# A change to a kernel

A Trainium2 kernel in raw Bass. Each change is traced through the code before it is run; then its result is given, and at the end why.

## The inputs

From the reference program:

~~~python
kernel_name = 'mk_sandwich_d1_jaxref_r8_bdc7f3'
_drawn_inputs = setup_inputs
def setup_inputs(seed: int=0):
    np.random.seed(seed)
    _w = jnp.asarray
    def _L0_attn_setup():
        import jax, jax.numpy as jnp
        import numpy as np
        B, T, C = (64, 32, 128)
        N_HEAD, HEAD_SIZE, KV_RANK = (16, 64, 128)
        BLOCK_SIZE = 32
        key = jax.random.key(seed)
        ks = jax.random.split(key, 5)
        HD = N_HEAD * HEAD_SIZE
        def init(k, shape):
            fan_in = shape[0]
            bound = 1.0 / np.sqrt(fan_in)
            return jax.random.uniform(k, shape, jnp.float32, -bound, bound)
        return {'x': jax.random.normal(ks[0], (B, T, C), jnp.float32), 'w_kv_down': init(ks[1], (C, KV_RANK)), 'w_kv_up': init(ks[2], (KV_RANK, 2 * HD)), 'w_q': init(ks[3], (C, HD)), 'w_out': init(ks[4], (HD, C))}
    _L0_attn_in = _L0_attn_setup()
    def _L0_ffn_setup():
        import jax, jax.numpy as jnp
        import numpy as np
        B, S, D, F, E = (1, 128, 128, 512, 8)
        EPS = 1e-05
        def _sublayer(xs, g, b, W1e, b1e, W2e, b2e):
            mu = jnp.mean(xs, axis=-1, keepdims=True)
            var = jnp.mean(jnp.square(xs - mu), axis=-1, keepdims=True)
            h = (xs - mu) * jax.lax.rsqrt(var + EPS) * g + b
            return xs + jax.nn.relu(h @ W1e.T + b1e) @ W2e.T + b2e
        key = jax.random.key(seed)
        ks = jax.random.split(key, 4)
        x = jax.random.normal(ks[0], (B, S, D), jnp.float32)
        centroids = jax.random.normal(ks[1], (E, D), jnp.float32) * 0.1
        gamma = jnp.ones((E, D), jnp.float32)
        beta = jnp.zeros((E, D), jnp.float32)
        W1 = jax.random.normal(ks[2], (E, F, D), jnp.float32) * 0.02
        b1 = jnp.zeros((E, F), jnp.float32)
        W2 = jax.random.normal(ks[3], (E, D, F), jnp.float32) * 0.02
        b2 = jnp.zeros((E, D), jnp.float32)
        return {'x': x, 'centroids': centroids, 'gamma': gamma, 'beta': beta, 'W1': W1, 'b1': b1, 'W2': W2, 'b2': b2}
    _L0_ffn_in = _L0_ffn_setup()
    _d = {'L0_attn_x': _L0_attn_in['x'], 'L0_attn_w_kv_down': _L0_attn_in['w_kv_down'], 'L0_attn_w_kv_up': _L0_attn_in['w_kv_up'], 'L0_attn_w_q': _L0_attn_in['w_q'], 'L0_attn_w_out': _L0_attn_in['w_out'], 'L0_ffn_centroids': _L0_ffn_in['centroids'], 'L0_ffn_gamma': _L0_ffn_in['gamma'], 'L0_ffn_beta': _L0_ffn_in['beta'], 'L0_ffn_W1': _L0_ffn_in['W1'], 'L0_ffn_b1': _L0_ffn_in['b1'], 'L0_ffn_W2': _L0_ffn_in['W2'], 'L0_ffn_b2': _L0_ffn_in['b2']}
    _x0 = _d['L0_attn_x']
    _d['L0_attn_x'] = jax.random.normal(jax.random.fold_in(jax.random.key(seed), 1), (32, 256, 128), dtype=_x0.dtype)
    del _x0
    return _d
def setup_inputs(seed=0):
    import zlib
    import numpy as np
    out = dict(_drawn_inputs(seed))
    spreads = {'L0_ffn_gamma': (1.0, 0.6),
     'L0_ffn_beta': (0.0, 2.0),
     'L0_ffn_b1': (0.0, 0.755),
     'L0_ffn_b2': (0.0, 0.1)}
    factors = {}
    for name, (base, spread) in spreads.items():
        noise = np.random.default_rng([zlib.crc32(name.encode()), seed]).standard_normal(out[name].shape)
        drawn = base * np.exp(spread * noise) if base else spread * noise
        out[name] = jnp.asarray(drawn.astype(out[name].dtype))
    for name, factor in factors.items():
        out[name] = (out[name] * factor).astype(out[name].dtype)
    return out
~~~

## The kernel

This version passes the check below. Parts that the changes do not touch are left out, as marked.

~~~python
from contextlib import ExitStack
import concourse.bass as bass
from concourse import mybir
ALU = mybir.AluOpType
ACT = mybir.ActivationFunctionType
AX = mybir.AxisListType
F32 = mybir.dt.float32
F32R = mybir.dt.float32r
BF16 = mybir.dt.bfloat16
U32 = mybir.dt.uint32
I32 = mybir.dt.int32
# ... lines 12 to 23 stand in the diff
    ntok, C = x.shape
    T = 256
    NB = ntok // T
    HD = wup.shape[1] // 2
    D = 64
    NH = HD // D
    E = cent_t.shape[1]
    FB = ffn_w.shape[2] // (2 * P)
    PAIRS = NH // 2
    SLOTS = 2 * PAIRS
    ITERS = NB // 2
# ... lines 35 to 41 stand in the diff
        def sb(name, shape, dt=F32):
            return ctx.enter_context(nc.sbuf_tensor(name, shape, dt))
# ... lines 44 to 47 left out
        psT = ps("psT", [P, 2, T])
# ... lines 49 to 59 left out
        gam = sb("gam", [P, E])
        bet = sb("bet", [P, E])
        wx = sb("wx", [P, E, 2 * FB * P + FB + 1])
        B1, W2 = FB * P, FB * P + FB
        ident = sb("ident", [P, P])
        mask = sb("mask", [P, 384])
        before = sb("before", [P, P], BF16)
        onesb = sb("onesb", [P, P], BF16)
        neg_half = sb("neg_half", [P, 2])
        eps_t = sb("eps_t", [P, 2])
# ... lines 70 to 72 left out
        xres = sb("xres", [P, 2, 2, P])
# ... lines 74 to 82 left out
        t_hi = sb("t_hi", [P, 2, 2, T], F32R)
        t_lo = sb("t_lo", [P, 2, 2, T], F32R)
        nmax = sb("nmax", [P, 4, 2, 2])
        rsum = sb("rsum", [P, 4, 2, 2])
# ... lines 87 to 94 stand in the diff
        st2 = sb("st2", [P, 2, 6])
        mv2 = sb("mv2", [P, 2, 2])
# ... lines 97 to 107 stand in the diff
        first = sb("first", [P, 2])
# ... lines 109 to 118 left out
        kv_t = sb("kv_t", [P, 2, HD // P, P])
        names = """w_loaded qo_loaded ffnw_loaded consts_ready kv_done kv_copied ab_done ab_hi_done ab_split
            bias_done bias_added weights_ready
            x_loaded xr_loaded st1_done mv1_done ve1_done rs1_done xn_ready xk_hi_done xn_tr xt_hi_done x_split xk_split
# ... lines 123 to 133 stand in the diff
        cnti = sb("cnti", [P, 2, E], I32)
# ... lines 135 to 138 left out
        tixi = sb("tixi", [P, TILES], I32)
        past = sb("past", [P, TILES, E])
        pastn = sb("pastn", [P, TILES, E])
        texp = sb("texp", [P, TILES])
# ... lines 143 to 170 stand in the diff
        psH = psS[:].rearrange("p b (j t) -> p (b j) t", j=2)
        psN, psY, psO = psU, psT, psZ
# ... lines 173 to 178 stand in the diff
                m0 = eng.snap(it * FU)
# ... lines 180 to 187 stand in the diff
                row = eng.value_load(ends[0:1, e:e + 1], min_val=0, max_val=(e + 1) * REGION - PAD)
                eng.dma_start(rows[bass.ds(row, PAD), :].rearrange("(t p) c -> p t c", p=P),
                              padr[:]).then_inc(S["pad_stored"], 16)
        def ffn_sp(sp):
            sp.wait_ge(S["table_ready"], 1)
            def slot(m0, n0, s, live):
                if not live(0):
                    return
                if live(FU):
# ... lines 197 to 202 stand in the diff
                             ).then_inc(f_loaded[s], 16)
            ffn_phases(sp, slot)
        def ffn_pe(pe):
            mm = nc.tensor.matmul
# ... lines 207 to 280 stand in the diff
            k = [0]
            def link(ins):
                k[0] += 1
                ins.then_inc(S["table_steps"], 1)
                dve.wait_ge(S["table_steps"], k[0])
            dve.wait_ge(S["dest_ready"], NB)
# ... lines 287 to 300 left out
            link(v.tensor_reduce(tpre[:], pastn[:], AX.X, ALU.add))
            link(v.tensor_tensor(trow[:, 0, :], tix[:], tpre[:], ALU.subtract))
            link(v.tensor_scalar(trow[:, 1, :], trow[:, 0, :], float(T), None, ALU.mult))
            link(v.scalar_tensor_tensor(trow[:, 2, :], texp[:], float(REGION), trow[:, 1, :], ALU.mult, ALU.add))
# ... lines 305 to 392 stand in the diff
            if not isinstance(value, int):
                eng.compute_val(value)
            eng.wait_ge(S["x_loaded"], 16)
            eng.wait_ge(what, value)
# ... lines 397 to 399 left out
        def phases(eng, slot):
            for s in range(SLOTS):
                slot(0, 0, s, lambda lag: s >= lag, lambda d: s // PAIRS >= d)
            if ITERS > 2:
                with hinted_loop(eng, 1, ITERS - 1) as it:
                    g0 = eng.snap(it * SLOTS)
# ... lines 406 to 414 left out
        def _(sp):
# ... lines 416 to 421 left out
            for dst_, src in ((wq_s[:], wq_t), (wo_s[:], wo)):
                sp.dma_start(dst_, src).then_inc(S["qo_loaded"], 16)
            for dst_, src in ((cent[:], cent_t), (gam[:], gamma_t), (bet[:], beta_t),
                              (wx[:, 0:E // 2], ffn_w[:, 0:E // 2]), (wx[:, E // 2:], ffn_w[:, E // 2:])):
                sp.dma_start(dst_, src).then_inc(S["ffnw_loaded"], 16)
            sp.wait_ge(S["x_loaded"], 16)
            load_x(xin, 1, 1, S["x_loaded"])
            def slot(g0, b0, s, live, live_b):
                r, db = s % PAIRS, s // PAIRS
                if r == 0 and live_b(-2):
                    sp.wait_ge(S["xn_ready"], b0 + db + 1)
                    sp.wait_ge(S["x_loaded"], 16 * (b0 + db + 2))
                    load_x(xin, db, b0 + db + 2, S["x_loaded"])
                if r == 3 and live_b(1):
# ... lines 436 to 441 stand in the diff
            FFN["sp"](sp)
        @block.tensor
        def _(pe):
            mm = nc.tensor.matmul
# ... lines 446 to 485 left out
            def slot(g0, b0, s, live, live_b):
# ... lines 487 to 588 left out
        def _(act):
            cp = lambda o, i: nc.scalar.activation(o, i, ACT.Copy)
# ... lines 591 to 600 left out
            def xt_top(par):
                cp(xt_hi[:, par, :], psM[:, 0:T]).then_inc(S["xt_hi_done"], 1)
            act.wait_ge(S["xn_tr"], 1)
            xt_top(0)
            def slot(g0, b0, s, live, live_b):
                r, db = s % PAIRS, s // PAIRS
                def exps(q, lag):
                    pb = (s - lag) % 4
                    a, z = QCOLS[q]
                    act.wait_ge(S["nmax_ready"], 2 * (g0 + s - lag) + 1 + q)
                    for h in range(2):
                        last = nc.scalar.activation(prob[:, pb, h, a:z], nscore[:, (s - lag) % 2, h, a:z], ACT.Exp,
# ... lines 613 to 618 stand in the diff
                        act.wait_ge(S["s_ready"], 2 * PAIRS * (b0 + db))
                    xt_top((db + 1) % 2)
                if r == 4 and live_b(2):
                    act.wait_ge(S["f_tr"], b0 + db - 1)
                    cp(ft[:], psM[:, 0:T]).then_inc(S["ft_ready"], 1)
                if r == 6 and live_b(1):
                    act.wait_ge(S["u_done"], PAIRS * (b0 + db))
# ... lines 626 to 639 stand in the diff
                        act.wait_ge(S["s_ready"], 2 * (g0 + s - 1))
                    cp(t_hi[:, s % 2], psT[:]).then_inc(S["t_hi_done"], 1)
                if live(4):
                    act.wait_ge(S["pt_ready"], g0 + s - 3)
                    if live(6):
                        act.wait_ge(S["z_ready"], g0 + s - 5)
                    cp(p_hi[:, s % 2], psP[:, :, 0:384]).then_inc(S["p_hi_done"], 1)
# ... lines 647 to 661 left out
        def _(dve):
            v = nc.vector
            def stats(src, st, st_done):
                for t in range(2):
                    last = v.bn_stats(st[:, t, :], src(t))
                last.then_inc(st_done, 1)
# ... lines 668 to 672 left out
            def normalise(dst_, src, mv, rs, done):
                for t in range(2):
                    last = v.tensor_scalar(dst_(t), src(t), mv[:, t, 0:1], rs(t), ALU.subtract, ALU.mult)
                last.then_inc(done, 1)
# ... lines 677 to 696 left out
            def slot(g0, b0, s, live, live_b):
                misc_early(g0, b0, s, live, live_b)
                route(b0, s, live_b, 0)
                if live(0):
                    dve.wait_ge(S["t_hi_done"], g0 + s + 1)
                    v.tensor_tensor(t_lo[:, s % 2], psT[:], t_hi[:, s % 2].bitcast(F32),
                                    ALU.subtract).then_inc(S["t_split"], 1)
                route(b0, s, live_b, 1)
                if setup_slot(s, live):
                    matrices_rest(2 * s + 2)
                    matrices_rest(2 * s + 3)
                def score_max(q):
                    p1, n1 = (s - 1) % 4, (s - 1) % 2
                    a, z = QCOLS[q]
                    wait_apart(dve, S["s_ready"], 2 * (g0 + s - 1) + 1 + q)
                    for h in range(2):
                        last = v.tensor_tensor_reduce(nscore[:, n1, h, a:z], psQ[q][:, h, :], mask[:, a:z],
                                                      -1.0, -MASKED, ALU.add, ALU.min, nmax[:, p1, h, q:q + 1])
                    last.then_inc(S["nmax_ready"], 1)
                if live(1):
                    score_max(0)
                route(b0, s, live_b, 2)
                if live(4):
                    dve.wait_ge(S["p_hi_done"], g0 + s - 3)
                    v.tensor_tensor(p_lo[:, s % 2], psP[:, :, 0:384], p_hi[:, s % 2].bitcast(F32),
                                    ALU.subtract).then_inc(S["p_split"], 1)
                route(b0, s, live_b, 3)
                if live(1):
                    score_max(1)
                route(b0, s, live_b, 4)
                if live(2):
                    p2 = (s - 2) % 4
                    dve.wait_ge(S["probs_ready"], 2 * (g0 + s - 1))
                    v.reciprocal(rinv[:, p2].rearrange("p h q -> p (h q)"),
                                 rsum[:, p2].rearrange("p h q -> p (h q)")).then_inc(S["rinv_ready"], 1)
                misc_late(g0, b0, s, live, live_b)
                if live(5):
                    dve.wait_ge(S["z_hi_done"], g0 + s - 4)
                    v.tensor_tensor(z_lo[:, (s - 5) % 2], psZ[:], z_hi[:, (s - 5) % 2].bitcast(F32),
                                    ALU.subtract).then_inc(S["z_split"], 1)
            def route(b0, s, live_b, k):
                r, db = s % PAIRS, s // PAIRS
                if r not in (5, 6) or not live_b(2):
                    return
# ... lines 741 to 751 stand in the diff
                            last = v.scalar_tensor_tensor(hitr[:, t, :], scv[:, t, :], best[:, t:t + 1], rev_e[:],
                                                          ALU.is_ge, ALU.mult)
                        last.then_inc(S["argmax_steps"], 1)
                    elif k == 2:
                        dve.wait_ge(S["argmax_steps"], 3 * n + 2)
                        v.tensor_reduce(first[:], hitr[:], AX.X, ALU.max).then_inc(S["argmax_steps"], 1)
                    elif k == 3:
                        dve.wait_ge(S["argmax_steps"], 3 * n + 3)
# ... lines 760 to 762 left out
                else:
                    if k == 4 and db == 0 and not live_b(0):
                        dve.wait_ge(S["dest_steps"], 3 * n + 3)
                        v.tensor_copy(ends[:], base[:, 1 - db, :]).then_inc(S["ends_ready"], 1)
                    if k == 0:
                        dve.wait_ge(S["ranked"], n + 1)
                        v.tensor_tensor(dsv, scv, base[:, db, :].unsqueeze(1).broadcast_to([P, 2, E]), ALU.add)
                        v.tensor_tensor(base[:, 1 - db, :], psM[:, 2 * E:3 * E], base[:, db, :],
                                        ALU.add).then_inc(S["dest_steps"], 1)
                    elif k == 1:
                        dve.wait_ge(S["dest_steps"], 3 * n + 1)
                        v.tensor_tensor(dsel[:], dsv, oh[:], ALU.mult).then_inc(S["dest_steps"], 1)
                    elif k == 2:
                        dve.wait_ge(S["dest_steps"], 3 * n + 2)
                        v.tensor_reduce(dstf[:], dsel[:], AX.X, ALU.add).then_inc(S["dest_steps"], 1)
                    elif k == 3:
                        dve.wait_ge(S["dest_steps"], 3 * n + 3)
# ... lines 780 to 789 stand in the diff
                if r == 2 and live_b(-1):
                    prep_turned((db + 1) % 2, b0 + db + 2)
                if r == 3 and live_b(-2):
# ... lines 793 to 802 stand in the diff
                    dve.wait_ge(S["a_tr"], b0 + db)
                    stats(lambda t: psM[:, t * P:(t + 1) * P], st2, S["st2_done"])
            def misc_late(g0, b0, s, live, live_b):
                r, db = s % PAIRS, s // PAIRS
# ... lines 807 to 813 left out
                    aggregate(st1, mv1, S["st1_done"], S["mv1_done"], 2)
# ... lines 815 to 821 stand in the diff
                    aggregate(st2, mv2, S["st2_done"], S["mv2_done"], b0 + db)
            dve.wait_ge(S["consts_ready"], 1)
            phases(dve, slot)
            FFN["dve"](dve)
        @block.gpsimd
        def _(pool):
            g = nc.gpsimd
            def inv_sqrt(dst_, ve, src, mv_done, ve_done, done, n):
                pool.wait_ge(mv_done, n)
                g.tensor_tensor(ve[:], src, eps_t[:], ALU.add).then_inc(ve_done, 1)
                pool.wait_ge(ve_done, n)
                g.tensor_tensor(dst_, ve[:], neg_half[:], ALU.pow).then_inc(done, 1)
# ... lines 834 to 841 left out
            def step(ins):
                nst[0] += 1
                ins.then_inc(steps, 1)
                pool.wait_ge(steps, nst[0])
# ... lines 846 to 858 left out
            step(g.iota(iota_i[:], [[REGION, E]], base=0, channel_multiplier=0))
            step(g.tensor_copy(base[:, 0, :], iota_i[:]))
            step(g.tensor_copy(regb[:], iota_i[:]))
# ... lines 862 to 867 stand in the diff
            pool.wait_ge(S["pads_ready"], 1)
            pool.dma_start(rows[E * REGION:E * REGION + T, :].rearrange("(t p) c -> p t c", p=P),
                           padr[:, 0:2]).then_inc(S["rows_written"], 16)
            prep_split(0, 1)
            def normalise(dst_, src, mv, rs, done):
                for t in range(2):
                    last = g.tensor_scalar(dst_(t), src(t), mv[:, t, 0:1], rs(t), ALU.subtract, ALU.mult)
                last.then_inc(done, 1)
# ... lines 876 to 882 left out
            def slot(g0, b0, s, live, live_b):
                r, db = s % PAIRS, s // PAIRS
# ... lines 885 to 924 stand in the diff
                    if live_b(1):
                        wait_apart(pool, S["z_ready"], PAIRS * (b0 + db))
                    prep_split((db + 1) % 2, b0 + db + 2)
                if r == 6 and live_b(-2):
                    prep_norm(db, b0 + db + 3)
# ... lines 930 to 939 stand in the diff
           L0_ffn_gamma, L0_ffn_beta, L0_ffn_W1, L0_ffn_b1, L0_ffn_W2, L0_ffn_b2):
# ... lines 941 to 944 left out
    C = shape[-1]
    HD = L0_attn_w_q.shape[1]
    E, F, _ = L0_ffn_W1.shape
# ... lines 948 to 971 left out
~~~

## The check

Each version is built for the chip and then run in the instruction-level simulator with its race detector on. The run must end, and the outputs must be finite and agree with the reference within bounds. A version can fail by a data race, a semaphore race, a deadlock, NaN or inf, wrong values, a read of memory that it has not written, or a refusal by the build. The simulator fills memory that was never written with NaN and refuses most reads of bytes that still belong to an earlier tile.

## Change 1, to the kernel above

~~~diff
--- before.py
+++ after.py
@@ -12,12 +12,10 @@
 P = 128
 EPS = 1e-5
 MASKED = -3.0e38
-C_RSTD = 128
-C_SHIFT = 129
-C_RSTD2 = 130
-C_SCORE = 131
-C_ID = 132
-ROW = 136
+C_GAIN = 128
+C_EPS = 129
+C_ID = 130
+ROW = 132
 NOWHERE = 1 << 20
 QCOLS = ((0, P), (P, 3 * P))
 def block_kernel(nc, x, wd_t, wup, wq_t, wo, cent_t, gamma_t, beta_t, ffn_w, out):
@@ -35,7 +33,6 @@
     PAD = 2 * T
     REGION = ntok + T
     TILES = ntok // T + E - 1
-    TILES += -TILES % 8
     assert C == P and PAIRS == 8 and NB % 2 == 0 and ITERS >= 2
     rows = nc.dram_tensor("routed_rows", [E * REGION + T, ROW], F32, kind="Internal").ap()
     with ExitStack() as ctx:
@@ -87,8 +84,8 @@
         rinv = sb("rinv", [P, 4, 2, 2])
         nscore = sb("nscore", [P, 2, 2, 384])
         prob = sb("prob", [P, 4, 2, 384])
-        p_hi = sb("p_hi", [P, 2, 2, 384], F32R)
-        p_lo = sb("p_lo", [P, 2, 2, 384], F32R)
+        p_both = sb("p_both", [P, 2, 2, 2, 384], F32R)
+        p_hi, p_lo = p_both[:, 0], p_both[:, 1]
         z_hi = sb("z_hi", [P, 2, 2, T], F32R)
         z_lo = sb("z_lo", [P, 2, 2, T], F32R)
         at = sb("at", [P, T])
@@ -97,11 +94,19 @@
         ve2 = sb("ve2", [P, 2])
         rs2 = sb("rs2", [P, 2])
         an = sb("an", [P, 2, P])
+        x1 = sb("x1", [P, 2, 2, P])
         pay = sb("pay", [P, 2, 2, ROW])
         st3 = sb("st3", [P, 2, 6])
         mv3 = sb("mv3", [P, 2, 2])
         ve3 = sb("ve3", [P, 2])
+        rs3 = sb("rs3", [P, 2])
         w3 = sb("w3", [P, 3, 2])
+        rstd2 = sb("rstd2", [P, 2])
+        sq2 = sb("sq2", [P, 2])
+        best = sb("best", [P, 2])
+        ea = sb("ea", [P, 2])
+        ea1 = sb("ea1", [P, 2])
+        alpha = sb("alpha", [P, 2])
         fn = sb("fn", [P, 2, P])
         ft = sb("ft", [P, T])
         hitr = sb("hitr", [P, 2, E])
@@ -123,11 +128,9 @@
             t_ready t_hi_done t_split s_ready nmax_ready probs_ready rinv_ready norm_ready pt_ready p_hi_done p_split
             z_ready z_hi_done z_split u_done u_copied a_tr st2_done mv2_done ve2_done rs2_done a_norm x1_ready
             st3_done mv3_done r3_steps f_ready f_tr ft_ready scored argmax_steps onehot_ready ranked dest_steps
-            dest_ready rows_written"""
+            dest_ready rows_written x1_stored nn_stored exp_done alpha_steps gain_steps gain_ready"""
         S = {n: sem(n) for n in names.split()}
         FU = 8
-        W1W = FB * P + FB
-        WW = W1W + FB * P + 1
         regb = sb("regb", [P, E])
         padr = sb("padr", [P, PAD // P, ROW])
         cnt = sb("cnt", [P, E])
@@ -143,28 +146,30 @@
         tpre = sb("tpre", [P, TILES])
         trow = sb("trow", [P, 3, TILES])
         table = sb("table", [P, TILES, 2], I32)
-        fin = sb("fin", [P, FU, 2, ROW])
-        ff = sb("ff", [P, FU, 2, P])
-        nn = sb("nn", [P, 2, P])
-        nt = sb("nt", [P, 2, T])
-        wst = sb("wst", [P, 4, WW])
-        assert 2 * HD == 2 * FB * T
+        late = prob[:].rearrange("p a h k -> p (a h k)")
+        FIN = FU * 2 * ROW
+        fin = late[:, 0:FIN].rearrange("p (f t c) -> p f t c", f=FU, t=2)
+        gg = late[:, FIN:FIN + 4 * P].rearrange("p (b t c) -> p b t c", b=2, t=2)
+        nt_hi = sb("nt_hi", [P, 2, T], F32R)
+        nt_lo = sb("nt_lo", [P, 2, T], F32R)
+        w1 = sb("w1", [P, E, 2, FB * P], F32R)
+        w1st = p_both[:].rearrange("p m b h k -> p (m b h k)")[:, 0:4 * FB * P].rearrange(
+            "p (b m f) -> p b m f", b=2, m=2)
+        w2st = kv_t[:].rearrange("p (b m) j c -> p b (m j c)", b=2).rearrange("p b (m f) -> p (b m) f", m=2)
+        biases = sb("biases", [P, E, FB + 1])
+        bst = sb("bst", [P, 4, FB + 1])
+        assert 2 * HD == 2 * FB * T and HD // P == 2 * FB
         hid = wup_s[:].rearrange("p (b j t) -> p b j t", b=2, j=FB)
         yt = sb("yt", [P, T])
-        ea = sb("ea", [P, FU, 2])
-        ea1 = sb("ea1", [P, 2])
-        alpha = sb("alpha", [P, FU, 2])
-        gg = sb("gg", [P, 2, 2, P])
         gst = sb("gst", [P, 2, 6])
         carry = sb("carry", [P, 1])
         gmv = sb("gmv", [P, 2, 2, 2])
         gve = sb("gve", [P, 2])
         grs = sb("grs", [P, 2, 2])
-        on = sb("on", [P, 2, P])
-        res = sb("res", [P, 2, 2, P])
-        for n in """pads_ready pad_stored ends_ready table_steps table_ready wst_ready exp_done nt_ready
-            relu_a relu_d ff_done nn_ready n_tr h_done yt_done yt_ready y_tr alpha_steps g_steps gmv_ready gve_done
-            grs_ready on_ready res_ready""".split():
+        on = sb("on", [P, 2, 2, P])
+        for n in """pads_ready pad_stored ends_ready table_steps table_ready w1_hi_done w1_split w1st_ready w2st_ready
+            nt_hi_done nt_ready relu_a relu_d n_tr h_done yt_done yt_ready y_tr g_steps gmv_ready gve_done
+            grs_ready on_ready""".split():
             S[n] = sem(n)
         f_loaded = [sem(f"f_loaded{i}") for i in range(FU)]
         stored = [sem(f"stored{i}") for i in range(FU)]
@@ -173,6 +178,7 @@
         def hinted_loop(eng, first, end):
             return nc.Fori(first, end, engines=bass.OrderedEngineSet([eng.engine]), hint_back_edge=True)
         def ffn_phases(eng, slot):
+            rest = TILES % FU
             for s in range(FU):
                 slot(0, 0, s, lambda lag: s >= lag)
             with hinted_loop(eng, 1, TILES // FU) as it:
@@ -180,8 +186,11 @@
                 n0 = eng.snap(it * 16)
                 for s in range(FU):
                     slot(m0, n0, s, lambda lag: True)
-            for s in range(5):
-                slot(TILES, TILES // FU * 16, s, lambda lag: s < lag)
+            n = TILES // FU
+            for s in range(FU):
+                slot(n * FU, n * 16, s, lambda lag: s - lag < rest)
+            for s in range(rest + 6 - FU):
+                slot((n + 1) * FU, (n + 1) * 16, s, lambda lag: s + FU - lag < rest)
         def pad(eng, experts):
             eng.wait_ge(S["ends_ready"], 1)
             for e in experts:
@@ -197,6 +206,7 @@
                     sp.wait_ge(stored[s], n0 + n0)
                 row = sp.value_load(table[0:1, bass.ds(m0 + s, 1), 0], min_val=0, max_val=E * REGION)
                 if s == 0 and not live(FU):
+                    sp.wait_ge(S["z_ready"], PAIRS * NB)
                     sp.wait_ge(S["rows_written"], 16 + 32 * NB)
                     sp.wait_ge(S["pad_stored"], 16 * E)
                 sp.dma_start(fin[:, s], rows[bass.ds(row, T), :].rearrange("(t p) c -> p t c", p=P)
@@ -207,74 +217,78 @@
             def slot(m0, n0, s, live):
                 if live(1):
                     pe.wait_ge(S["nt_ready"], m0 + s)
-                    pe.wait_ge(S["wst_ready"], m0 + s)
+                    pe.wait_ge(S["w1st_ready"], m0 + s)
                     if live(2):
                         pe.wait_ge(S["relu_a"], m0 + s - 1)
                         pe.wait_ge(S["relu_d"], m0 + s - 1)
+                    b = (s - 1) % 2
                     for j in range(FB):
-                        last = mm(psH[:, j, :], wst[:, (s - 1) % 4, j * P:(j + 1) * P], nt[:, (s - 1) % 2, :],
-                                  start=True, stop=True)
+                        for n, (m, nt) in enumerate(((1, nt_hi), (0, nt_lo), (0, nt_hi))):
+                            last = mm(psH[:, j, :], w1st[:, b, m, j * P:(j + 1) * P], nt[:, b, :],
+                                      start=(n == 0), stop=(n == 2))
                     last.then_inc(S["h_done"], 1)
                 if live(3):
                     pe.wait_ge(S["yt_ready"], m0 + s - 2)
                     if live(4):
-                        pe.wait_ge(S["g_steps"], 2 * (m0 + s - 3))
+                        pe.wait_ge(S["g_steps"], 2 * (m0 + s - 3) - 1)
                     for t in range(2):
                         last = nc.tensor.transpose(psO[:, t, 0:P], yt[:, t * P:(t + 1) * P], ident[:])
                     last.then_inc(S["y_tr"], 1)
                 if live(0):
-                    pe.wait_ge(S["nn_ready"], m0 + s + 1)
+                    pe.wait_ge(f_loaded[s], n0 + 16)
                     if live(1):
                         pe.wait_ge(S["nt_ready"], m0 + s)
                     for t in range(2):
-                        last = nc.tensor.transpose(psN[:, t * P:(t + 1) * P], nn[:, t, :], ident[:])
+                        last = nc.tensor.transpose(psN[:, t * P:(t + 1) * P], fin[:, s, t, 0:P], ident[:])
                     last.then_inc(S["n_tr"], 1)
                 if live(2):
                     pe.wait_ge(S["relu_a"], m0 + s - 1)
                     pe.wait_ge(S["relu_d"], m0 + s - 1)
+                    pe.wait_ge(S["w2st_ready"], m0 + s - 1)
                     if live(3):
                         pe.wait_ge(S["yt_ready"], m0 + s - 2)
                     for j in range(FB):
-                        a = W1W + j * P
-                        last = mm(psY[:, 0, :], wst[:, (s - 2) % 4, a:a + P], hid[:, s % 2, j, :],
+                        last = mm(psY[:, 0, :], w2st[:, (s - 2) % 4, j * P:(j + 1) * P], hid[:, s % 2, j, :],
                                   start=(j == 0), stop=(j == FB - 1))
                     last.then_inc(S["yt_done"], 1)
             ffn_phases(pe, slot)
         def ffn_act(act):
             act.wait_ge(S["table_ready"], 1)
             act.wait_ge(S["bias_added"], 1)
-            act.wait_ge(S["weights_ready"], 1)
+            act.wait_ge(S["w1_split"], E)
+            act.wait_ge(S["z_ready"], PAIRS * NB)
             def slot(m0, n0, s, live):
+                if live(3):
+                    act.wait_ge(S["yt_done"], m0 + s - 2)
+                    if live(4):
+                        act.wait_ge(S["y_tr"], m0 + s - 3)
+                    nc.scalar.activation(yt[:], psY[:, 0, :], ACT.Identity,
+                                         bias=bst[:, (s - 3) % 4, FB:FB + 1]).then_inc(S["yt_ready"], 1)
                 if live(0):
-                    if live(4):
-                        act.wait_ge(S["yt_done"], m0 + s - 3)
-                        act.wait_ge(S["yt_ready"], m0 + s - 3)
-                        act.wait_ge(S["relu_d"], m0 + s - 3)
                     e = act.value_load(table[0:1, bass.ds(m0 + s, 1), 1], min_val=0, max_val=E - 1)
-                    nc.scalar.activation(wst[:, s % 4, :], wx[:, bass.ds(e, 1), :].rearrange("p a c -> p (a c)"),
-                                         ACT.Copy).then_inc(S["wst_ready"], 1)
-                    act.wait_ge(f_loaded[s], n0 + 16)
-                    nc.scalar.activation(ea[:, s, :], fin[:, s, :, C_SCORE], ACT.Exp,
-                                         scale=-1.0).then_inc(S["exp_done"], 1)
-                    act.wait_ge(S["n_tr"], m0 + s + 1)
                     if live(2):
                         act.wait_ge(S["h_done"], m0 + s - 1)
-                    nc.scalar.activation(nt[:, s % 2, :], psN[:, 0:T], ACT.Copy).then_inc(S["nt_ready"], 1)
+                    nc.scalar.activation(w1st[:, s % 2].rearrange("p m f -> p (m f)"),
+                                         w1[:, bass.ds(e, 1)].rearrange("p a m f -> p (a m f)"),
+                                         ACT.Copy).then_inc(S["w1st_ready"], 1)
                 if live(1):
                     act.wait_ge(S["h_done"], m0 + s)
                     if live(3):
                         act.wait_ge(S["yt_done"], m0 + s - 2)
-                    w = wst[:, (s - 1) % 4, :]
                     for j in range(2):
                         last = nc.scalar.activation(hid[:, (s - 1) % 2, j, :], psH[:, j, :], ACT.Relu,
-                                                    bias=w[:, FB * P + j:FB * P + j + 1])
+                                                    bias=bst[:, (s - 1) % 4, j:j + 1])
                     last.then_inc(S["relu_a"], 1)
-                if live(2):
-                    act.wait_ge(S["yt_done"], m0 + s - 1)
-                    if live(3):
-                        act.wait_ge(S["y_tr"], m0 + s - 2)
-                    nc.scalar.activation(yt[:], psY[:, 0, :], ACT.Identity,
-                                         bias=wst[:, (s - 2) % 4, WW - 1:WW]).then_inc(S["yt_ready"], 1)
+                if live(0):
+                    act.wait_ge(S["n_tr"], m0 + s + 1)
+                    cp = lambda o, i: nc.scalar.activation(o, i, ACT.Copy)
+                    cp(nt_hi[:, s % 2, :], psN[:, 0:T]).then_inc(S["nt_hi_done"], 1)
+                    if live(4):
+                        act.wait_ge(S["yt_done"], m0 + s - 3)
+                        act.wait_ge(S["relu_d"], m0 + s - 3)
+                    cp(w2st[:, s % 4, :], wx[:, bass.ds(e, 1), W2:W2 + FB * P].rearrange("p a c -> p (a c)"))
+                    cp(bst[:, s % 4, :], biases[:, bass.ds(e, 1), :].rearrange("p a c -> p (a c)")
+                       ).then_inc(S["w2st_ready"], 1)
             ffn_phases(act, slot)
         def ffn_dve(dve):
             v = nc.vector
@@ -305,88 +319,67 @@
             v.tensor_scalar(table[:, :, 0], trow[:, 2, :], float(E * REGION), None, ALU.min)
             v.tensor_scalar(table[:, :, 1], texp[:], float(E - 1), None, ALU.min).then_inc(S["table_ready"], 1)
             def slot(m0, n0, s, live):
-                if live(0):
-                    dve.wait_ge(f_loaded[s], n0 + 16)
-                    for t in range(2):
-                        last = v.tensor_scalar(ff[:, s, t, :], fin[:, s, t, 0:P], fin[:, s, t, C_RSTD:C_RSTD + 1],
-                                               fin[:, s, t, C_SHIFT:C_SHIFT + 1], ALU.mult, ALU.add)
-                    last.then_inc(S["ff_done"], 1)
-                if live(0):
-                    dve.wait_ge(S["ff_done"], m0 + s + 1)
-                    if live(1):
-                        dve.wait_ge(S["n_tr"], m0 + s)
-                    for t in range(2):
-                        last = v.tensor_scalar(nn[:, t, :], ff[:, s, t, :], fin[:, s, t, C_RSTD2:C_RSTD2 + 1], None,
-                                               ALU.mult)
-                    last.then_inc(S["nn_ready"], 1)
+                if live(4):
+                    b, sf = s % 2, (s - 4) % FU
+                    m = m0 + s - 4
+                    dve.wait_ge(S["y_tr"], m + 1)
+                    for t in range(2):
+                        last = v.scalar_tensor_tensor(gg[:, b, t, :], psO[:, t, 0:P], fin[:, sf, t, C_GAIN:C_GAIN + 1],
+                                                      fin[:, sf, t, 0:P], ALU.mult, ALU.add)
+                    last.then_inc(S["g_steps"], 1)
+                    dve.wait_ge(S["g_steps"], 2 * m + 1)
+                    for t in range(2):
+                        last = v.bn_stats(gst[:, t, :], gg[:, b, t, :])
+                    last.then_inc(S["g_steps"], 1)
+                    dve.wait_ge(S["g_steps"], 2 * m + 2)
+                    v.tensor_copy(carry[:], gst[:, 0, 0:1])
+                    for t in range(2):
+                        last = v.bn_aggr(gmv[:, b, t, :], gst[:, t, :])
+                    last.then_inc(S["gmv_ready"], 1)
                 if live(1):
                     dve.wait_ge(S["h_done"], m0 + s)
+                    dve.wait_ge(S["w2st_ready"], m0 + s)
                     if live(3):
                         dve.wait_ge(S["yt_done"], m0 + s - 2)
-                    w = wst[:, (s - 1) % 4, :]
                     for j in range(2, FB):
                         last = v.tensor_scalar(hid[:, (s - 1) % 2, j, :], psH[:, j, :],
-                                               w[:, FB * P + j:FB * P + j + 1], 0.0, ALU.add, ALU.max)
+                                               bst[:, (s - 1) % 4, j:j + 1], 0.0, ALU.add, ALU.max)
                     last.then_inc(S["relu_d"], 1)
-                if live(4):
-                    b = s % 2
-                    dve.wait_ge(S["grs_ready"], m0 + s - 3)
-                    if live(5):
-                        dve.wait_ge(S["res_ready"], m0 + s - 4)
-                    for t in range(2):
-                        last = v.tensor_scalar(on[:, t, :], gg[:, b, t, :], gmv[:, b, t, 0:1], grs[:, b, t:t + 1],
+                if live(5):
+                    b = (s - 5) % 2
+                    dve.wait_ge(S["grs_ready"], m0 + s - 4)
+                    if live(7):
+                        dve.wait_ge(stored[(s - 7) % FU], n0 + n0 + (32 if s >= 7 else 0))
+                    for t in range(2):
+                        last = v.tensor_scalar(on[:, b, t, :], gg[:, b, t, :], gmv[:, b, t, 0:1], grs[:, b, t:t + 1],
                                                ALU.subtract, ALU.mult)
                     last.then_inc(S["on_ready"], 1)
-                if live(3):
-                    b, sf = (s - 3) % 2, (s - 3) % FU
-                    m = m0 + s - 3
-                    dve.wait_ge(S["y_tr"], m + 1)
-                    for t in range(2):
-                        last = v.scalar_tensor_tensor(gg[:, b, t, :], psO[:, t, 0:P], alpha[:, sf, t:t + 1],
-                                                      ff[:, sf, t, :], ALU.mult, ALU.add)
-                    last.then_inc(S["g_steps"], 1)
-                if live(3):
-                    dve.wait_ge(S["g_steps"], 2 * m + 1)
-                    for t in range(2):
-                        last = v.bn_stats(gst[:, t, :], gg[:, b, t, :])
-                    last.then_inc(S["g_steps"], 1)
                 if live(0):
-                    dve.wait_ge(S["exp_done"], m0 + s + 1)
-                    v.tensor_scalar(ea1[:], ea[:, s, :], 1.0, None, ALU.add).then_inc(S["alpha_steps"], 1)
-                if live(3):
-                    dve.wait_ge(S["g_steps"], 2 * m + 2)
-                    v.tensor_copy(carry[:], gst[:, 0, 0:1])
-                    for t in range(2):
-                        last = v.bn_aggr(gmv[:, b, t, :], gst[:, t, :])
-                    last.then_inc(S["gmv_ready"], 1)
-                if live(0):
-                    dve.wait_ge(S["alpha_steps"], m0 + s + 1)
-                    v.reciprocal(alpha[:, s, :], ea1[:])
+                    dve.wait_ge(S["nt_hi_done"], m0 + s + 1)
+                    v.tensor_tensor(nt_lo[:, s % 2, :], psN[:, 0:T], nt_hi[:, s % 2, :].bitcast(F32),
+                                    ALU.subtract).then_inc(S["nt_ready"], 1)
             ffn_phases(dve, slot)
         def ffn_pool(pool):
             g = nc.gpsimd
+            pool.wait_ge(S["x1_stored"], 16 * NB)
             def slot(m0, n0, s, live):
                 if live(4):
-                    m, b, sf = m0 + s - 4, (s - 4) % 2, (s - 4) % FU
-                    pool.wait_ge(S["on_ready"], m + 1)
-                    if live(6):
-                        pool.wait_ge(stored[(s - 6) % FU], n0 + n0 + (32 if s >= 6 else 0))
-                    g.tensor_tensor(res[:, b], on[:], fin[:, sf, :, 0:P], ALU.add).then_inc(S["res_ready"], 1)
-                if live(3):
-                    m3, b3 = m0 + s - 3, (s - 3) % 2
-                    pool.wait_ge(S["gmv_ready"], m3 + 1)
-                    g.tensor_tensor(gve[:], gmv[:, b3, :, 1], eps_t[:], ALU.add).then_inc(S["gve_done"], 1)
-                    pool.wait_ge(S["gve_done"], m3 + 1)
-                    g.tensor_tensor(grs[:, b3, :], gve[:], neg_half[:], ALU.pow).then_inc(S["grs_ready"], 1)
-                if live(4):
-                    wait_apart(pool, S["res_ready"], m + 1)
+                    m, b, sf = m0 + s - 4, s % 2, (s - 4) % FU
+                    pool.wait_ge(S["gmv_ready"], m + 1)
+                    g.tensor_tensor(gve[:], gmv[:, b, :, 1], fin[:, sf, :, C_EPS], ALU.add).then_inc(S["gve_done"], 1)
+                    pool.wait_ge(S["gve_done"], m + 1)
+                    g.tensor_tensor(grs[:, b, :], gve[:], neg_half[:], ALU.pow).then_inc(S["grs_ready"], 1)
+                if live(5):
+                    m, b, sf = m0 + s - 5, (s - 5) % 2, (s - 5) % FU
+                    wait_apart(pool, S["on_ready"], m + 1)
                     for t in range(2):
                         g.indirect_dma_start(out, bass.IndirectOffsetOnAxis(
-                            ap=fin[:, sf, t, C_ID:C_ID + 1].bitcast(U32), axis=0), res[:, b, t, :], None,
-                            bounds_check=ntok - 1, oob_is_err=False).then_inc(stored[sf], 16)
+                            ap=fin[:, sf, t, C_ID:C_ID + 1].bitcast(U32), axis=0), on[:, b, t, :], None,
+                            bounds_check=ntok - 1, oob_is_err=False,
+                            compute_op=ALU.add).then_inc(stored[sf], 16)
             ffn_phases(pool, slot)
             for i in range(FU):
-                pool.wait_ge(stored[i], TILES // FU * 32)
+                pool.wait_ge(stored[i], (TILES - i + FU - 1) // FU * 32)
         FFN = {"sp": ffn_sp, "pe": ffn_pe, "act": ffn_act, "dve": ffn_dve, "pool": ffn_pool}
         block = ctx.enter_context(nc.Block())
         def wait_apart(eng, what, value):
@@ -436,6 +429,10 @@
                     if live_b(2):
                         sp.wait_ge(S["x1_ready"], b0 + db - 1)
                     load_x(xres, (db - 1) % 2, b0 + db - 1, S["xr_loaded"])
+                if r == 2 and live_b(2):
+                    sp.wait_ge(S["x1_ready"], b0 + db - 1)
+                    sp.dma_start(out[bass.ds((b0 + db - 2) * T, T), :].rearrange("(t p) c -> p t c", p=P),
+                                 x1[:, db]).then_inc(S["x1_stored"], 16)
                 if not live(0) and s == 6:
                     pad(sp, range(0, E // 2))
             phases(sp, slot)
@@ -613,6 +610,10 @@
                                                     bias=nmax[:, pb, h, q:q + 1], scale=-1.0,
                                                     accum_out=rsum[:, pb, h, q:q + 1])
                     last.then_inc(S["probs_ready"], 1)
+                if not live(0) and 1 <= s <= E:
+                    act.wait_ge(S["ffnw_loaded"], 5 * 16)
+                    nc.scalar.activation(w1[:, s - 1, 0, :], wx[:, s - 1, 0:FB * P], ACT.Copy,
+                                         scale=gam[:, s - 1:s]).then_inc(S["w1_hi_done"], 1)
                 if r == 2 and live_b(-1):
                     act.wait_ge(S["xn_tr"], b0 + db + 2)
                     if live_b(1):
@@ -626,14 +627,11 @@
                     if live_b(2):
                         act.wait_ge(S["a_tr"], b0 + db - 1)
                     cp(at[:], psU[:, 0:T]).then_inc(S["u_copied"], 1)
+                if r == 6 and live_b(2):
+                    act.wait_ge(S["argmax_steps"], 3 * (b0 + db) - 5)
+                    nc.scalar.activation(ea[:], best[:], ACT.Exp, scale=-1.0).then_inc(S["exp_done"], 1)
                 if not live(0) and s == 6:
                     pad(act, range(E // 2, E))
-                if not live(0) and s == 7:
-                    act.wait_ge(S["bias_done"], E // 2 + 1)
-                    for e in range(E):
-                        last = nc.scalar.activation(wx[:, e, 0:FB * P], wx[:, e, 0:FB * P], ACT.Copy,
-                                                    scale=gam[:, e:e + 1])
-                    last.then_inc(S["weights_ready"], 1)
                 if live(0):
                     act.wait_ge(S["t_ready"], g0 + s + 1)
                     if live(2):
@@ -741,11 +739,10 @@
                 n = b0 + db - 2
                 scv = psM[:, 0:2 * E].rearrange("p (t e) -> p t e", t=2)
                 dsv = psM[:, 3 * E:5 * E].rearrange("p (t e) -> p t e", t=2)
-                best = pay[:, db, :, C_SCORE]
                 if r == 5:
                     if k == 0:
                         dve.wait_ge(S["scored"], n + 1)
-                        v.tensor_reduce(best, scv, AX.X, ALU.max).then_inc(S["argmax_steps"], 1)
+                        v.tensor_reduce(best[:], scv, AX.X, ALU.max).then_inc(S["argmax_steps"], 1)
                     elif k == 1:
                         dve.wait_ge(S["argmax_steps"], 3 * n + 1)
                         for t in range(2):
@@ -780,10 +777,16 @@
                         v.tensor_copy(dst[:, db, :], dstf[:]).then_inc(S["dest_ready"], 1)
             def misc_early(g0, b0, s, live, live_b):
                 r, db = s % PAIRS, s // PAIRS
+                if not live(0) and 1 <= s <= E:
+                    dve.wait_ge(S["w1_hi_done"], s)
+                    v.scalar_tensor_tensor(w1[:, s - 1, 1, :], wx[:, s - 1, 0:FB * P], gam[:, s - 1:s],
+                                           w1[:, s - 1, 0, :].bitcast(F32), ALU.mult,
+                                           ALU.subtract).then_inc(S["w1_split"], 1)
                 if not live(0) and s == 9:
                     dve.wait_ge(S["bias_done"], E // 2 + 1)
                     b1v = wx[:, :, B1:W2]
-                    v.tensor_tensor(b1v, psT[:, 0, 0:E * FB].rearrange("p (e j) -> p e j", e=E), b1v,
+                    v.tensor_copy(biases[:, :, FB:FB + 1], wx[:, :, W2 + FB * P:W2 + FB * P + 1])
+                    v.tensor_tensor(biases[:, :, 0:FB], psT[:, 0, 0:E * FB].rearrange("p (e j) -> p e j", e=E), b1v,
                                     ALU.add).then_inc(S["bias_added"], 1)
                 if r == 2 and live_b(2):
                     aggregate(st3, mv3, S["st3_done"], S["mv3_done"], b0 + db - 1)
@@ -793,10 +796,6 @@
                     dve.wait_ge(S["xn_ready"], b0 + db + 2)
                     prep_stats(db, b0 + db + 3)
                 if r == 4 and live_b(2):
-                    n = b0 + db - 1
-                    dve.wait_ge(S["r3_steps"], 6 * n - 4)
-                    v.scalar_tensor_tensor(pay[:, db, :, C_SHIFT], mv3[:, :, 0], -1.0, pay[:, db, :, C_RSTD],
-                                           ALU.mult, ALU.mult)
                     v.tensor_copy(pay[:, db, :, C_ID].bitcast(U32), idf[:, db, :])
                     v.tensor_scalar(idf[:, 1 - db, :], idf[:, db, :], float(T), None, ALU.add)
                 if r == 7 and live_b(1):
@@ -815,7 +814,12 @@
                 if r == 1 and live_b(2):
                     n = b0 + db - 1
                     dve.wait_ge(S["x1_ready"], n)
-                    stats(lambda t: pay[:, db, t, 0:P], st3, S["st3_done"])
+                    stats(lambda t: x1[:, db, t, :], st3, S["st3_done"])
+                if r == 6 and live_b(2):
+                    dve.wait_ge(S["exp_done"], b0 + db - 1)
+                    v.tensor_scalar(ea1[:], ea[:], 1.0, None, ALU.add).then_inc(S["alpha_steps"], 1)
+                    dve.wait_ge(S["alpha_steps"], 2 * (b0 + db) - 3)
+                    v.reciprocal(alpha[:], ea1[:]).then_inc(S["alpha_steps"], 1)
                 if r == 3 and live_b(-2):
                     aggregate(st1, mv1, S["st1_done"], S["mv1_done"], b0 + db + 3)
                 if r == 7 and live_b(1):
@@ -862,6 +866,7 @@
             step(g.iota(tixi[:], [[1, TILES]], base=0, channel_multiplier=0))
             step(g.tensor_copy(tix[:], tixi[:]))
             step(g.memset(padr[:], 0.0))
+            step(g.memset(padr[:, :, C_EPS:C_EPS + 1], EPS))
             g.memset(padr[:, :, C_ID:C_ID + 1].bitcast(U32), NOWHERE).then_inc(S["pads_ready"], 1)
             step(g.iota(iota_i[:, 0:2], [[P, 2]], base=0, channel_multiplier=1))
             g.tensor_copy(idf[:, 0, :], iota_i[:, 0:2]).then_inc(S["consts_ready"], 1)
@@ -885,40 +890,40 @@
                 if r == 0 and not live(s + 1) and not live_b(1):
                     prep_rstd(2)
                     prep_norm(1, 2)
-                if live(2):
-                    p2 = (s - 2) % 4
-                    pool.wait_ge(S["rinv_ready"], g0 + s - 1)
-                    for q, (a, z) in enumerate(((0, P), (P, 384))):
-                        pr = prob[:, p2, :, a:z]
-                        last = g.tensor_tensor(pr, pr, rinv[:, p2, :, q:q + 1].broadcast_to([P, 2, z - a]), ALU.mult)
-                    last.then_inc(S["norm_ready"], 1)
                 if r == 0 and live_b(2):
                     inv_sqrt(rs2[:], ve2, mv2[:, :, 1], S["mv2_done"], S["ve2_done"], S["rs2_done"], b0 + db - 1)
                 if r == 1 and live_b(2):
                     n = b0 + db - 1
                     pool.wait_ge(S["a_norm"], n)
                     pool.wait_ge(S["xr_loaded"], 16 * n)
-                    g.tensor_tensor(pay[:, db, :, 0:P], an[:], xres[:, db], ALU.add).then_inc(S["x1_ready"], 1)
+                    g.tensor_tensor(x1[:, db], an[:], xres[:, db], ALU.add).then_inc(S["x1_ready"], 1)
                 k = [6 * (b0 + db - 2) + (0 if r == 2 else 2)]
                 def link(ins):
                     k[0] = k[0] + 1
                     ins.then_inc(S["r3_steps"], 1)
                     pool.wait_ge(S["r3_steps"], k[0])
-                rs3 = pay[:, db, :, C_RSTD]
                 if r == 2 and live_b(2):
                     n = b0 + db - 2
                     pool.wait_ge(S["mv3_done"], n + 1)
                     link(g.tensor_tensor(ve3[:], mv3[:, :, 1], eps_t[:], ALU.add))
-                    g.tensor_tensor(rs3, ve3[:], neg_half[:], ALU.pow).then_inc(S["r3_steps"], 1)
+                    g.tensor_tensor(rs3[:], ve3[:], neg_half[:], ALU.pow).then_inc(S["r3_steps"], 1)
                     wait_apart(pool, S["r3_steps"], 6 * n + 2)
-                    normalise(lambda t: fn[:, t, :], lambda t: pay[:, db, t, 0:P], mv3,
-                              lambda t: pay[:, db, t, C_RSTD:C_RSTD + 1], S["f_ready"])
+                    normalise(lambda t: fn[:, t, :], lambda t: x1[:, db, t, :], mv3,
+                              lambda t: rs3[:, t:t + 1], S["f_ready"])
                 if r == 3 and live_b(2):
                     pool.wait_ge(S["rows_written"], 16 + 32 * (b0 + db - 2))
-                    link(g.tensor_tensor(w3[:, 0, :], mv3[:, :, 1], rs3, ALU.mult))
-                    link(g.tensor_tensor(w3[:, 1, :], w3[:, 0, :], rs3, ALU.mult))
+                    link(g.tensor_tensor(w3[:, 0, :], mv3[:, :, 1], rs3[:], ALU.mult))
+                    link(g.tensor_tensor(w3[:, 1, :], w3[:, 0, :], rs3[:], ALU.mult))
                     link(g.tensor_tensor(w3[:, 2, :], w3[:, 1, :], eps_t[:], ALU.add))
-                    link(g.tensor_tensor(pay[:, db, :, C_RSTD2], w3[:, 2, :], neg_half[:], ALU.pow))
+                    link(g.tensor_tensor(rstd2[:], w3[:, 2, :], neg_half[:], ALU.pow))
+                if r == 4 and live_b(2):
+                    n = b0 + db - 1
+                    wait_apart(pool, S["f_ready"], n)
+                    g.tensor_tensor(pay[:, db, :, 0:P], fn[:], rstd2[:].unsqueeze(2).broadcast_to([P, 2, P]),
+                                    ALU.mult).then_inc(S["nn_stored"], 1)
+                    g.tensor_tensor(sq2[:], rstd2[:], rstd2[:], ALU.mult).then_inc(S["gain_steps"], 1)
+                    pool.wait_ge(S["gain_steps"], 2 * n - 1)
+                    g.tensor_tensor(pay[:, db, :, C_EPS], sq2[:], eps_t[:], ALU.mult).then_inc(S["gain_steps"], 1)
                 if r == 4 and live_b(-2):
                     prep_rstd(b0 + db + 3)
                 if r == 5 and live_b(-1):
@@ -930,10 +935,23 @@
                 if r == 7 and live_b(2):
                     if not live(0) and db == 1:
                         pool.wait_ge(S["pad_stored"], 16 * E)
-                    wait_apart(pool, S["dest_ready"], b0 + db - 1)
+                    n = b0 + db - 1
+                    pool.wait_ge(S["alpha_steps"], 2 * n)
+                    g.tensor_tensor(pay[:, db, :, C_GAIN], rstd2[:], alpha[:], ALU.mult).then_inc(S["gain_ready"], 1)
+                    wait_apart(pool, S["dest_ready"], n)
+                    pool.wait_ge(S["gain_ready"], n)
+                    pool.wait_ge(S["nn_stored"], n)
+                    pool.wait_ge(S["gain_steps"], 2 * n)
                     for t in range(2):
                         g.indirect_dma_start(rows, bass.IndirectOffsetOnAxis(ap=dst[:, db, t:t + 1], axis=0),
                                              pay[:, db, t, :], None).then_inc(S["rows_written"], 16)
+                if live(2):
+                    p2 = (s - 2) % 4
+                    pool.wait_ge(S["rinv_ready"], g0 + s - 1)
+                    for q, (a, z) in enumerate(((0, P), (P, 384))):
+                        pr = prob[:, p2, :, a:z]
+                        last = g.tensor_tensor(pr, pr, rinv[:, p2, :, q:q + 1].broadcast_to([P, 2, z - a]), ALU.mult)
+                    last.then_inc(S["norm_ready"], 1)
             phases(pool, slot)
             FFN["pool"](pool)
 def kernel(L0_attn_x, L0_attn_w_kv_down, L0_attn_w_kv_up, L0_attn_w_q, L0_attn_w_out, L0_ffn_centroids,
~~~

### Trace

1. The hunks, in order.
- Constants: C_GAIN, C_EPS, C_ID, ROW 136 to 132. TILES is no longer rounded up.
- Buffers: `p_both` holds `p_hi` and `p_lo`. New are `x1`, `rs3`, `rstd2`, `sq2`, `best`, `w1`, `biases`, `bst`, `nt_hi`, `nt_lo`. `fin` and `gg` alias `prob`, `w1st` aliases `p_both`, `w2st` aliases `kv_t`, and `on` is doubled.
- Semaphores: x1_stored, nn_stored, gain_*, w1_*, w1st_ready, w2st_ready, nt_hi_done. `res_ready`, `wst_ready`, `ff_done`, `nn_ready` go.
- `ffn_phases`: ragged tail. FFN on SP, PE, ACT, DVE and Pool is rewritten. The output is now an accumulating indirect DMA.
- Attention part: SP stores `x1` to `out`, ACT and DVE build `w1`, the sigmoid moves to r 6, Pool fills `pay` at r 4 and r 7, and the `prob` scaling moves to the end of the slot.

2. Tail of `ffn_phases`. ntok = 32*256 = 8192, NB = 32, ITERS = 16, E = 8, so TILES = 32+7 = 39, n = 4, rest = 7. Prologue: tiles 0-7. Loop it = 1..3: tiles 8-31. Tail `slot(32, 64, s)` is live(0) for s 0..6, tiles 32-38. The second tail has `rest + 6 - FU` = 5 slots with m0 = 40, and lag 5 is live for s 0..3, tiles 35-38. The final wait `(TILES - i + FU - 1) // FU * 32` gives 160 for i 0..6 and 128 for i = 7, whose tiles are 7, 15, 23, 31. The counts are right.

3. `on` reuse. Tile m = m0+s-5 overwrites tile m-2, stored on slot (s-7)%8. At s = 7, it = 1 the wait is 32+32 = 64, which covers tiles 0 and 8. At s = 0, m0 = 40 it is stored[1] >= 160: tiles 1, 9, 17, 25, 33. `dve.wait_ge(stored[(s - 7) % FU], ...)` closes it.

4. Aliases. `prob` has 4*2*384 = 3072 floats. `fin` takes 8*2*132 = 2112 and `gg` 512, together 2624. `w1st` takes 2048 of the 3072 in `p_both`. `kv_t` is [P,2,8,128] = 2048 floats, so `w2st` is [P,4,512]. Is `fin` loaded over live probabilities? SP waits `z_ready` 256 before its first load, and ACT waits the same before writing `w1st` and `w2st`. PE completes matmuls in program order by the Trainium skill's page on TensorE, so the attention's PE reads are over. Closed.

5. Space. Gone are about 40.5 KB (`fin` 8704, `ff` 8192, `nn` 1024, `nt` 2048, `wst` 16464, `gg` 2048, `res` 2048). Added are `w1` 32768, `nt_hi`+`nt_lo` 4096, `x1` 2048, `on` 1024 and small ones. Growth is about nil.

6. Arithmetic. The payload is nn = ff*rstd2, gain = rstd2*alpha, eps = rstd2²*eps. So gg = rstd2*(ff + alpha*y), and its normalisation with the scaled eps equals the old one. Pad rows hold zeros, EPS in C_EPS and NOWHERE in C_ID, so var + eps is positive. `out` gets x1 and then += on. The adds follow `pool.wait_ge(S["x1_stored"], 16 * NB)`, so the accumulate never meets an unfinished store. Token ids are unique. Values hold.

7. `w1`. For slots 1..8 of the drain ACT writes `w1[:, s-1, 0]`, DVE waits `w1_hi_done` s and writes the low half. ACT later waits `w1_split` 8. PE reads `w1st` after `w1st_ready` m0+s, and ACT overwrites it after `h_done` m0+s-1, tile s-2. Closed.

8. `best`, `ea`, `alpha` in block b, n = b-2. DVE writes `best` at r 5 (count 3n+1), ACT waits 3b-5 = 3n+1, DVE waits `exp_done` b-1, then alpha_steps 2b-3 before the reciprocal, and Pool waits 2(b-1). Every read follows its writer.

9. `bst` on ACT. Slot s-1 ends with `cp(bst[:, ...]).then_inc(S["w2st_ready"], 1)` for tile s-1. In slot s ACT reads it as `bias=bst[:, (s - 1) % 4, j:j + 1]` after `h_done` m0+s. Does that imply the write? PE's h for that tile waited `nt_ready` and `w1st_ready` m0+s, both fed by ACT instructions issued before the `bst` copy, and relu counts one tile back. DVE's `relu_d` waits `w2st_ready` m0+s, ACT does not, and PE's wait on it comes after `h_done`. So no semaphore covers this same-engine read after write; only the w1st copy (and, from slot 3, the yt activation) stands between. The Trainium skill's page on VectorE reports one intervening DVE op removes staleness there; for this ScalarE case it does not say. A possible finding.

10. `x1` buffer reuse. Writer on Pool, block b, r 1: `g.tensor_tensor(x1[:, db], an[:], xres[:, db], ALU.add)`. Its waits are `a_norm` n and `xr_loaded` 16*n, n = b-1. Readers: DVE stats, Pool normalise, and at r 2 SP's `sp.dma_start(out[...], x1[:, db]).then_inc(S["x1_stored"], 16)`.
Run: block b = 2 writes x1[:,0], and SP issues the store of token block 0 from x1[:,0]. b = 3 uses x1[:,1]. At b = 4, r 1, Pool overwrites x1[:,0]. What waits for the store's read? `x1_stored` is a new name and its only wait is in `ffn_pool`, after all blocks. The r 3 wait `rows_written` concerns DMAs out of `pay`, which used to hold x1 and was protected by it. Moving the data to `x1` left that protection behind.

11. Could `xr_loaded` order it indirectly? At b = 4 Pool waits `xr_loaded` 48, a load SP issues at block 3, r 3, after the store of block 2. SP issue order is not completion order. The Trainium skill's page on DMA says that within one queue of one engine a later descriptor's completion implies an earlier one has finished reading, but it also names the completion semaphore as the ordering an author has. So on silicon the bytes are very likely already read. By semaphores, the DMA read of x1[:,0] and Pool's write two blocks later remain unordered, and this repeats for every block to b = 33.

12. Remaining places. DVE and Pool accesses of x1 are chained through `st3_done`, `mv3_done` and `f_ready`. Pool's `pay` writes at r 4 follow the `rows_written` wait at r 3 for all earlier scatters. `psO` reuse waits g_steps 2(m0+s-3)-1, the step that reads it. FFN waits at each slot reach only earlier work, so no cycle appears.

13. Weighing. Values, counts, space and waiting cycles hold. The `x1` store has no wait before its source is rewritten; this is met first, in block 4 of the attention loop, on every schedule. The `bst` read on ACT is a second, weaker hole of the same kind. The forecast is a data race on `x1`; it would pass only if queue order on SP counts as ordering and the same-engine read is tolerated.

Verdict before the run: it fails with a data race (chance of passing: 27 in 100).

### Result

The version failed with a data race.

~~~text
RaceCondition: Single-core race (core 0)
READ(bst) without proper synchronization with prior op WRITE(bst) which is Activation instruction #1960, but this READ is only synchronized with Activation instructions through #1958.
Prior Instruction I-4808 : ACT Activation out=[dt.float32@bst_set:[[20, 128], [1, 5]]] in=[dt.float32@biases_set:R[Activation_tmp_4806][[40, 128], [1, 5]], 0, 1, 0] func=ActivationFunctionType.Copy  update:S[w2st_ready]++1
Current Instruction I-4826 : ACT Activation wait:S[h_done]>=1 out=[dt.float32@wup_s_set:[[2048, 128], [1, 256]]] in=[dt.float32@psS_set:[[1024, 128], [1, 256]], dt.float32@bst_set:[[20, 128], [1, 1]], 1, 0] func=ActivationFunctionType.Relu 
~~~

## Trying a fix

Step 9 found this. The Relu I-4826, waiting only `h_done` >= 1, reads `bst` written by I-4808 (#1960), while ACT is synchronized through #1958. The repair must make ACT observe that copy's `w2st_ready`, count m0 + s, before the bias read.

~~~diff
--- before.py
+++ after.py
@@ -276,4 +276,5 @@
                     if live(3):
                         act.wait_ge(S["yt_done"], m0 + s - 2)
+                    act.wait_ge(S["w2st_ready"], m0 + s)
                     for j in range(2):
                         last = nc.scalar.activation(hid[:, (s - 1) % 2, j, :], psH[:, j, :], ACT.Relu,
~~~

Tile s-1's `bst` copy raised `w2st_ready` to m0 + s one slot earlier, so the wait is satisfiable and also covers the later `yt` bias read. The `x1` store is ordered by the following `xres` load in each ring, through `xr_loaded`. Remaining risks are DVE rewriting `gg` after its own `on` read, and the accumulating stores into `out`, both reached only after the reported read. Chance of passing: 77 in 100.

The patched version failed with a data race.

~~~text
RaceCondition: Single-core race (core 0)
WRITE(gve) without proper synchronization with prior op READ(gve) which is Pool instruction #1275, but this WRITE is only synchronized with Pool instructions through #1274.
Prior Instruction I-8453 :  PL TensorTensor wait:S[gve_done]>=1 out=[dt.float32@grs_set:[[4, 128], [1, 2]]] in=[dt.float32@gve_set:[[2, 128], [1, 2]], dt.float32@neg_half_set:[[2, 128], [1, 2]]] op=AluOpType.pow  update:S[grs_ready]++1
Current Instruction I-8455 :  PL TensorTensor wait:S[gmv_ready]>=2 out=[dt.float32@gve_set:[[2, 128], [1, 2]]] in=[dt.float32@gmv_set+5:[[8, 128], [2, 2]], dt.float32@prob_set+393:[[3072, 128], [132, 2]]] op=AluOpType.add  update:S[gve_done]++1
~~~

### A second try, on top of the first

The `bst` message is gone; another fault that it hid now shows. In Pool slot 4, I-8453 (#1275) computes `grs` of tile 0 from `gve`. In slot 5, I-8455 rewrites `gve` for tile 1 after waiting only `gmv_ready` >= 2, so Pool is synchronized through #1274. `gve_done` >= 1 covers the first add, not the pow that reads it. The change removed `res_ready`, and its new `wait_apart(pool, S["on_ready"], m + 1)` for tile 0 comes after tile 1's rewrite. Pool needs `grs_ready` at m before tile m's add. DVE has the same slip: slot s-1 reads `gg` for `on` of tile m-2, and slot s rewrites that half for tile m, while `y_tr` covers only work before that read. It needs `on_ready` at m-1.

~~~diff
--- before.py
+++ after.py
@@ -324,4 +324,6 @@
                     b, sf = s % 2, (s - 4) % FU
                     m = m0 + s - 4
+                    if live(6):
+                        dve.wait_ge(S["on_ready"], m - 1)
                     dve.wait_ge(S["y_tr"], m + 1)
                     for t in range(2):
@@ -367,4 +369,6 @@
                 if live(4):
                     m, b, sf = m0 + s - 4, s % 2, (s - 4) % FU
+                    if live(5):
+                        pool.wait_ge(S["grs_ready"], m)
                     pool.wait_ge(S["gmv_ready"], m + 1)
                     g.tensor_tensor(gve[:], gmv[:, b, :, 1], fin[:, sf, :, C_EPS], ALU.add).then_inc(S["gve_done"], 1)
~~~

Both waits name increments issued by the same engine in the previous slot, so they cannot form a cycle. Tile 1 waits `grs_ready` >= 1, and tile 2 waits `on_ready` >= 1; the loop and tail keep those counts. DVE's own reuses of `gst`, `carry` and `gmv` are already covered by `g_steps`. What remains unproved is the accumulating DMA into `out` and its numbers, first reached just after this message. Chance of passing: 77 in 100.

The patched version passed the check.

The run confirms that the version passes the check with all three waits; it was not run on a chip. The `w2st_ready` and `grs_ready` waits cure the two reported faults. The `on_ready` wait was never tested alone, so the `gg` fault is not proven. The first forecast rested its `x1` ordering on the left-out `load_x`, and its list of remaining risks missed the rewrite of `gve`.

## Why change 1 failed

Issue order on ACT does not order a read after a write: the reader needs an explicit drain, or a wait that leads to the completion of that write or of a later ACT compute instruction. That rule is the first message's. Before the change the bias sat in `wst`, and PE waited `wst_ready` before its matmuls, so `h_done` covered the write.

The second message applies the same rule to a rewrite on Pool: a later write must be synchronized with the engine's own earlier read. Before the change, Pool waited `on_ready` for the previous tile before it rewrote `gve`. DVE had raised that count only after waiting `grs_ready`, so the pow was covered.

Chip harm is unclear. The Trainium skill's VectorE page measures stale same-engine reads, including a ScalarE accumulator output used as the next op's `scale`. For consecutive DVE ops, it says that one intervening DVE op removes the staleness. In the `bst` case a `w1st` copy stands between the write and the read on ACT.

The trace in hindsight. The headline cause, the `x1` store, was wrong; step 9 found the first reported pair, then rated it "A possible finding".

Two claims of step 13 are false. "this is met first, in block 4 of the attention loop, on every schedule": the first race reported is the `bst` read for tile 0, after that loop, with no report on `x1`. "a second, weaker hole": `bst` was the reported fault.

The patched version leaves the `x1` store and its overwrite as they were, so the check accepts them. Within one ring a later packet's write comes after an earlier packet's read. The `xr_loaded` load that step 11 cites therefore likely supplies the order, if its packets use the store's rings; `load_x` is left out, so this stays likely. If it holds, the claim of step 11 that, by semaphores, the read and Pool's write "remain unordered" is false too.

The trace never examined two same-engine reuses. Pool rewrites `gve` with no wait on its pow of the tile before, and the second run reported it. DVE rewrites `gg[:, b]` for tile m with no wait on its own `on` step for tile m-2. No run shows whether the check would report that one, since both were mended together.

To carry over. When a change splits one staged buffer into several copies with separate semaphores, check that each consumer's wait, even on the engine that made the copy, leads back to that copy's own increment or to that of a later compute instruction on the same engine, and not only to an earlier one. When it removes or moves a wait, check also which buffer reuses, same-engine ones included, that wait had ordered.
